# A change to a kernel

A Trainium2 kernel in raw Bass. Each change is traced through the code before it is run; then its result is given, and at the end why.

## The inputs

From the reference program:

~~~python
kernel_name = 'mk_gnn_resnorm_d4_gnn_r8_10d1a4'
~~~

The reference program's inputs, by name, type and shape:

~~~text
x: float32 [1250, 512]
src: int32 [21250]
dst: int32 [21250]
edge_attr_512: float32 [21250, 512]
L0_gnn_W1: float32 [512, 512]
L0_gnn_b1: float32 [512]
L0_gnn_W2: float32 [512, 512]
L0_gnn_b2: float32 [512]
L1_gnn_W1: float32 [512, 256]
L1_gnn_b1: float32 [256]
L1_gnn_W2: float32 [256, 512]
L1_gnn_b2: float32 [512]
L2_gnn_W: float32 [512, 512]
L2_gnn_b: float32 [512]
L3_gnn_W1: float32 [512, 512]
L3_gnn_b1: float32 [512]
L3_gnn_W2: float32 [512, 512]
L3_gnn_b2: float32 [512]
L3_gnn_gamma: float32 [512]
L3_gnn_beta: float32 [512]
~~~

## The kernel

This version passes the check below. Parts that the changes do not touch are left out, as marked.

~~~python
from contextlib import ExitStack
import concourse.bass as bass
from concourse import mybir
F32 = mybir.dt.float32
F32R = mybir.dt.float32r
BF16 = mybir.dt.bfloat16
F16 = mybir.dt.float16
I32 = mybir.dt.int32
ALU = mybir.AluOpType
ACT = mybir.ActivationFunctionType
AX = mybir.AxisListType
P = 128
N = 1250
D = 512
DH = 256
E = 21250
KC = D // P
NT = (N + P - 1) // P
TAIL = N - (NT - 1) * P
TPG = 4
GE = P * TPG
NG = (E + GE - 1) // GE
LAST = E - (NG - 1) * GE
LAST_P, LAST_R = divmod(LAST - P * 2, 2)
W = 38
NCODE = NT * W
CH = 418
CS = CH - 2
NCH = 3
CUTS = [(0, CH), (CH, 2 * CS + 2), (2 * CS + 2, N)]
BLOCK_SPAN = 7
BE = 256
NB = GE // BE
EW = 32
RING = 9
# ... lines 36 to 42 stand in the diff
CSTEP = 180
NODE_CUTS = [0] + [CSTEP * (i + 1) - 24 for i in range(6)] + [N]
NCUT = len(NODE_CUTS) - 1
CGROUPS = NG // NCUT
CMAX = max(b - a for a, b in zip(NODE_CUTS, NODE_CUTS[1:]))
# ... lines 48 to 50 left out
assert CS * (NCH - 1) + CH == N and NCODE <= 512 and NG == 2 + NT * HOTS and NG % 2 == 0 and NB * EW * 2 == P and CGROUPS * NCUT == NG
assert BLOCK_SPAN * GE + 1 <= 4096 and BE < LAST < GE and (TPG * 2 + 3) * NG <= 512
def rows(j):
    return P if j < NT - 1 else TAIL
def gnn_kernel(nc, x, src, dst, edge_attr, w01, b01, w02, b02, w11, b11, w12, b12, w2, b2,
               w31, b31, w32, b32, gamma, beta, out, x3_dram):
    with ExitStack() as ctx:
# ... lines 58 to 62 left out
        def at(name, shape, dtype, offset):
            return nc.alloc_sbuf_tensor_at(name, shape, dtype, offset=offset)
        def sb(name, shape, dtype):
            size = 2 if dtype in (BF16, F16) else 4
            n = 1
            for s in shape[1:]:
                n *= s
            return at(name, shape, dtype, place(n * size))
        def sem(name):
            return ctx.enter_context(nc.semaphore(name))
        xn = sb("xn", [P, NT, D], F32)
# ... lines 74 to 78 left out
        w12_s = sb("w12_s", [P, DH // P, D], F32)
        w2_at = cursor[0]
        w2_s = sb("w2_s", [P, KC, D], F32)
        w01_s, w02_s = (at(n, [P, KC, D], F32, r_w + i * KC * D * 4) for i, n in enumerate(("w01_s", "w02_s")))
        w31_s, w32_s = (at(n, [P, KC, D], F32, r_w + i * KC * D * 4) for i, n in enumerate(("w31_s", "w32_s")))
        counts = at("counts", [P, NT, N], F32R, r_c)
        countsT = at("countsT", [P, NT, N], F32R, r_a)
        counts_x = at("counts_x", [P, NT, N], F32, r_c)
        countsT_x = at("countsT_x", [P, NT, N], F32, r_a)
        def f32(ap):
            return ap if ap.dtype == F32 else ap.bitcast(F32)
        def diagonal_of(c):
            main = c[:, :, :].rearrange("p j n -> p (j n)")[:, 0:(NT - 1) * (N + P)].rearrange("p (j r) -> p j r", r=N + P)[:, :, 0:P]
            return main, c[:, NT - 1, (NT - 1) * P:N]
        xT0 = at("xT0", [P, KC, N], F32, r_z)
        u_hi = at("u_hi", [P, NT, D], F32R, r_h)
        a = r_a
        hot_code = at("hot_code", [P, HOTS, TPG, NCODE], BF16, a); a += HOTS * TPG * NCODE * 2
# ... lines 97 to 107 stand in the diff
        a = max(a, r_a + (KC * N * 4 + 2 * CH * 4 + 31) // 32 * 32)
        u_lo = at("u_lo", [P, NT, D], F32R, a)
        h1_hi0 = at("h1_hi0", [P, KC, N], F32R, r_z)
        h1_lo0 = at("h1_lo0", [P, KC, N], F32R, r_a)
        h1_f0 = at("h1_f0", [P, 2, CH], F32, r_a + KC * N * 4)
        w02_hi = at("w02_hi", [P, KC, D], F32R, r_w)
        w02_lo = at("w02_lo", [P, KC, D], F32R, r_w + KC * D * 4)
        row = {}
        for n in ("dst_i", "src_i"):
            row[n] = at("row_" + n, [NG, GE], I32, row_at); row_at += GE * 4
        for n in ("dst", "src"):
            row[n] = at("row_" + n, [NG, GE], F32, row_at); row_at += GE * 4
        base_row = at("base_row", [NG, 1 + NB, P], F32, row_at); row_at += (1 + NB) * P * 4
        assert row_at <= r_a + NT * N * 4
        fixc_dst = at("fixc_dst", [P, N], BF16, r_a)
        fixc_src = at("fixc_src", [P, P], BF16, r_a + 2 * TPG * NCODE * 2)
# ... lines 124 to 149 left out
        assert (XRING + RING_C) * TPG * D <= NT * N and (RING - RING_C) * TPG * D <= NT * N
        fix_hot = at("fix_hot", [P, N], F32, r_c + 2 * TPG * D * 4)
        ident = sb("ident", [P, P], F32)
        b02_b = sb("b02_b", [P, D], F32)
        b11_b = sb("b11_b", [P, DH], F32)
        b12_b = sb("b12_b", [P, D], F32)
        b2_b = sb("b2_b", [P, D], F32)
        cols = sb("cols", [P, 5, KC], F32)
        tabT = sb("tabT", [P, TPG * 2 + 1 + NB, NG], F32)
        relwT = sb("relwT", [P, TPG, NG], F32)
# ... lines 160 to 165 stand in the diff
        h1 = at("h1", [P, KC, CMAX], F32, w2_at + 2 * D * 4)
        assert 2 * D + KC * CMAX <= KC * D
        base_i = sb("base_i", [1, 1 + NB, NG], I32)
        gap = sb("gap", [1, 2 * NG - 1 + NG - BLOCK_SPAN + NCUT - 1], F32)
        flag3 = sb("flag3", [1, 4], F32)
        bad_col = sb("bad_col", [P, 1], F32)
        flag_i = sb("flag_i", [1, 1], I32)
        eps_s = sb("eps_s", [P, 1], F32)
        one_s = sb("one_s", [P, 1], F32)
# ... lines 175 to 177 left out
        stats = sb("stats", [P, 2, 6], F32)
        mv = sb("mv", [P, 2, 2], F32)
        std = sb("std", [P, 2], F32)
        rstd = sb("rstd", [P, 2], F32)
        nmr = sb("nmr", [P, 2], F32)
        deg = sb("deg", [P, 4, NT], F32)
        degt = sb("degt", [P, 4, NT], F32)
        bn_st = sb("bn_st", [P, KC, NCUT, 6], F32)
        bn_mv = sb("bn_mv", [P, KC, 2], F32)
# ... lines 187 to 193 stand in the diff
        bias_loaded = sem("bias_loaded")
        cols_loaded = sem("cols_loaded")
        consts = sem("consts")
        counts_set = sem("counts_set")
        row_pad = sem("row_pad")
        prep = sem("prep")
# ... lines 200 to 206 stand in the diff
        hot_ready, lo_ready, cnt_done, cnt_added = sem("hot_ready"), sem("lo_ready"), sem("cnt_done"), sem("cnt_added")
        fixc_hot, fixc_done, fixc_added = sem("fixc_hot"), sem("fixc_done"), sem("fixc_added")
        diag_added, diag_taken = sem("diag_added"), sem("diag_taken")
        agg_done = [sem(f"agg_done{i}") for i in range(3)]
        agg_evac = [sem(f"agg_evac{i}") for i in range(3)]
# ... lines 212 to 236 left out
        def node_rows(t):
            return t[0:(NT - 1) * P, :].rearrange("(j p) d -> p j d", p=P)
        def w_view(t):
            return t.rearrange("(k p) n -> p k n", p=P)
        def feature_cols(t):
            return t.rearrange("(c p) -> p c", p=P)
        def ea_rows(g):
            return edge_attr[g * GE:(g + 1) * GE, :].rearrange("(b p r) d -> p b (r d)", b=NB, r=2)
        def at_chunk(q):
            return CGROUPS * q + CGROUPS + 3
        def act_lo(g):
            return range(TPG - ACT_LOS[g % HOTS], TPG)
        def halves(i):
# ... lines 250 to 267 stand in the diff
                sp.dma_start(t[:, :], b.partition_broadcast(P)).then_inc(bias_loaded, 16)
            sp.dma_start(w11_s[:, :, :], w_view(w11)).then_inc(w1_loaded, 16)
            sp.dma_start(w12_s[:, :, :], w_view(w12)).then_inc(w1_loaded, 16)
            sp.dma_start(w2_s[:, :, :], w_view(w2)).then_inc(w2_loaded, 16)
            for i, b in enumerate((b31, b32, gamma, beta)):
                sp.dma_start(cols[:, 1 + i, :], feature_cols(b), allow_slow_non_contiguous=True).then_inc(cols_loaded, 16)
            sp.wait_ge(g_ready, NT)
            sp.dma_start(w31_s[:, :, :], w_view(w31)).then_inc(w3_loaded, 16)
            sp.dma_start(w32_s[:, :, :], w_view(w32)).then_inc(w3_loaded, 16)
            sp.wait_ge(agg_done[2], NCH * KC)
            def load(g):
                s = g % RING
                if g >= RING:
                    sp.wait_ge(scat_done, g - RING + 1)
                if g < NG - 1:
                    sp.dma_start(ea[s][:, :, :].rearrange("p (b r) d -> p b (r d)", b=NB), ea_rows(g)).then_inc(ea_loaded[s], 16)
                    return
                e0 = g * GE
                sp.dma_start(ea[s][:, 0:2, :].rearrange("p r d -> p (r d)"),
                             edge_attr[e0:e0 + BE, :].rearrange("(p r) d -> p (r d)", r=2)).then_inc(ea_loaded[s], 16)
                sp.dma_start(ea[s][0:LAST_P, 2:4, :].rearrange("p r d -> p (r d)"),
                             edge_attr[e0 + BE:e0 + BE + 2 * LAST_P, :].rearrange("(p r) d -> p (r d)", r=2)).then_inc(ea_loaded[s], 16)
# ... lines 290 to 292 left out
            for j in range(NT):
                sp.wait_ge(x_ready, 2 * NT + j + 1)
                sp.dma_start(x3_dram[j * P:j * P + rows(j), :], xn[0:rows(j), j, :]).then_inc(x3_stored, 16)
            sp.wait_ge(y_done, 3 * NT)
            for g in range(early, NG):
                load(g)
            for j in range(NT):
                sp.wait_ge(x_ready, 3 * NT + j + 1)
                sp.dma_start(out[j * P:j * P + rows(j), :], xn[0:rows(j), j, :]).then_inc(out_stored, 16)
            sp.wait_ge(x3_stored, 16 * NT)
            sp.wait_ge(out_stored, 16 * NT)
        @block.gpsimd
        def _(pool):
            pool.memset(ident[:, :], 0.0).then_inc(consts, 1)
            pool.wait_ge(consts, 1)
            pool.affine_select(out=ident[:, :], in_=ident[:, :], compare_op=ALU.not_equal, fill=1.0, base=0,
                               pattern=[[-1, P]], channel_multiplier=1).then_inc(consts, 1)
# ... lines 310 to 320 stand in the diff
                if g >= HOTS:
                    pool.wait_ge(cnt_done, g - HOTS + 1)
                for r in range(act_lo(g)[0]):
                    ins = pool.tensor_scalar(hot_lo[:, slot, r, :], iota_n[:, 0:P], src_loT[:, r, g:g + 1], None, ALU.is_equal)
                ins.then_inc(lo_ready, 1)
# ... lines 326 to 328 left out
            pool.tensor_tensor(w02_lo[:, :, :], w02_s[:, :, :], w02_hi[:, :, :].bitcast(F32), ALU.subtract).then_inc(w02_split, 1)
            pool.wait_ge(bias_loaded, 64)
            for j in range(NT):
                pool.tensor_tensor(xn[0:rows(j), j, :], xn[0:rows(j), j, :], b02_b[0:rows(j), :], ALU.add).then_inc(xb_ready[0], 1)
            pool.wait_ge(w11_split, 1)
            pool.tensor_tensor(w11_lo[:, :, :], w11_s[:, :, :], w11_hi[:, :, :].bitcast(F32), ALU.subtract).then_inc(w11_split, 1)
            for j in range(NT):
                pool.wait_ge(g_relu, j + 1)
                pool.tensor_tensor(g_lo[0:rows(j), j, :], g_f[0:rows(j), j % 4, :], g_hi[0:rows(j), j, :].bitcast(F32),
                                   ALU.subtract).then_inc(g_ready, 1)
            for j in range(NT):
                pool.wait_ge(xs_done, j + 1)
                pool.tensor_tensor(xs_lo[0:rows(j), j, :], xs_f[0:rows(j), j % 2, :], xs_hi[0:rows(j), j, :].bitcast(F32),
                                   ALU.subtract).then_inc(xs_ready, 1)
            pool.wait_ge(w2_split, 1)
            pool.tensor_tensor(w2_lo[:, :, :], w2_s[:, :, :], w2_hi[:, :, :].bitcast(F32), ALU.subtract).then_inc(w2_split, 1)
            for j in range(NT):
                pool.tensor_tensor(xn[0:rows(j), j, :], xn[0:rows(j), j, :], b2_b[0:rows(j), :], ALU.add).then_inc(xb_ready[2], 1)
# ... lines 347 to 350 left out
            with pool.If(irregular > 0):
                def fix_load(g, r, attrs):
                    n = g * TPG + r
                    pool.tensor_copy(idx4[:, 0, 0:1], srcT_i[:, r:r + 1, bass.ds(g, 1)].rearrange("p a b -> p (a b)")).then_inc(fix_idx, 1)
                    pool.wait_ge(fix_idx, n + 1)
                    pool.sem_inc(idx_seen, 1)
                    pool.indirect_dma_start(out=xg[:, 0, 0, :], out_offset=None, in_=x3_dram[:, :],
                                            in_offset=bass.IndirectOffsetOnAxis(ap=idx4[:, 0, 0:1], axis=0)).then_inc(fix_x, 16)
# ... lines 359 to 363 left out
                for r in range(TPG):
                    e0 = (NG - 1) * GE + r // 2 * BE
                    fix_load(NG - 1, r, edge_attr[e0 + r % 2:min(e0 + BE, E):2, :])
            def gather(g):
                slot = g % XRING
                for r in range(TPG):
                    if g >= XRING:
                        pool.wait_ge(add_done, TPG * (g - XRING) + r + 1)
                    pool.indirect_dma_start(out=xg[:, slot, r, :], out_offset=None, in_=x3_dram[:, :],
                                            in_offset=bass.IndirectOffsetOnAxis(ap=srcT_i[:, r, g:g + 1], axis=0)).then_inc(xg_loaded[slot][r], 16)
            for g in range(NG):
                gather(g)
        @block.scalar
        def _(act):
            def evac_T(n, j, dst_t):
                act.wait_ge(xT_done, n + 1)
                act.copy(dst_t[:, :, P * j:P * j + rows(j)],
# ... lines 381 to 391 stand in the diff
                if g >= HOTS:
                    act.wait_ge(cnt_done, g - HOTS + 1)
                for i, r in enumerate(act_lo(g)):
                    act.activation(hot_abs[:, slot, i, :], iota_n[:, 0:P], ACT.Abs, bias=src_loT[:, r, g:g + 1], scale=-1.0).then_inc(abs_ready, 1)
                for i, r in enumerate(act_lo(g)):
                    abs_made[0] += 1
                    act.wait_ge(abs_ready, abs_made[0])
                    ins = act.activation(hot_lo[:, slot, r, :], hot_abs[:, slot, i, :], ACT.Relu, bias=one_s[:, 0:1], scale=-1.0)
                ins.then_inc(act_lo_ready, 1)
            def evac_u(j):
                act.wait_ge(u_done, j + 1)
                act.copy(u_hi[0:rows(j), j, :], ps[0:rows(j), 2 + j % 2, :]).then_inc(u_evac, 1)
# ... lines 404 to 411 stand in the diff
                    for cc in range(nc_):
                        act.wait_ge(agg_done[layer], i * nc_ + cc + 1)
                        emit(cc, bass.ds(i * CS, CH))
            act.wait_ge(u_done, NT)
            act.wait_ge(w02_loaded, 16)
            act.copy(w02_hi[:, :, :], w02_s[:, :, :]).then_inc(w02_split, 1)
# ... lines 418 to 421 left out
            act.copy(w11_hi[:, :, :], w11_s[:, :, :]).then_inc(w11_split, 1)
# ... lines 423 to 425 left out
            def norm_and_turn(cT):
                for j in range(NT - 1):
                    sqrt_var(j)
                for t in range(3 * NT):
                    j, q = divmod(t, 3)
                    act.wait_ge(t_done, t + 1)
                    n0, n1 = 4 * P * q, min(4 * P * (q + 1), N)
                    act.copy(cT[0:rows(j), j, n0:n1], ps[0:rows(j), t % 4, 0:n1 - n0]).then_inc(t_evac, 1)
# ... lines 434 to 457 left out
            evac_agg(1, DH // P, lambda cc, n: act.copy(z1T[:, cc, n], ps[:, cc, 0:CH]).then_inc(agg_evac[1], 1))
            act.wait_ge(deg_step, 5)
            act.activation(degt[:, 3, :], degt[:, 2, :], ACT.Sqrt).then_inc(deg_sq, 1)
            def scale_x(j):
# ... lines 462 to 467 left out
                act.activation(xs_hi[0:rows(j), j, :], xn[0:rows(j), j, :], ACT.Copy, scale=deg[0:rows(j), 1, j:j + 1]).then_inc(xs_done, 1)
# ... lines 469 to 475 left out
            act.copy(w2_hi[:, :, :], w2_s[:, :, :]).then_inc(w2_split, 1)
            evac_agg(2, KC, lambda cc, n: act.copy(z2_hi[:, cc, n], ps[:, cc, 0:CH]).then_inc(z2_hi_ready, 1))
# ... lines 478 to 485 left out
            act.copy(hT[:, :, :], x3T[:, :, :]).then_inc(x3_copied, 1)
# ... lines 487 to 489 left out
            def evac_pair(m):
# ... lines 491 to 493 left out
                act.copy(zn[:, m % 2, :], ps[:, 4 + m % 2, :]).then_inc(zn_ready, 1)
# ... lines 495 to 512 left out
            for cc in range(KC):
                ins = act.activation(shift_d[:, cc, :], ident[:, :], ACT.Identity, scale=bn_t[:, 3, cc:cc + 1])
            ins.then_inc(hn_ready, 1)
            def normalise(j):
                act.wait_ge(nmr_ready, j + 1)
                act.activation(xn[0:rows(j), j, :], xn[0:rows(j), j, :], ACT.Identity, bias=nmr[0:rows(j), j % 2:j % 2 + 1],
                               scale=rstd[0:rows(j), j % 2:j % 2 + 1]).then_inc(x_ready, 1)
# ... lines 520 to 523 left out
            normalise(NT - 1)
        @block.vector
        def _(dve):
            steps = [0]
            def step(ins):
# ... lines 529 to 563 stand in the diff
                cut1, cut2 = NG + NG - 1, NG + NG - 1 + NG - BLOCK_SPAN
                dve.tensor_tensor(gap[:, 0:NG], hi_b, lo_b, ALU.subtract)
                dve.tensor_tensor(gap[:, NG:cut1], lo_b[:, 1:NG], hi_b[:, 0:NG - 1], ALU.subtract)
                dve.scalar_tensor_tensor(out=gap[:, cut1:cut2], in0=base[:, BLOCK_SPAN:NG], scalar=float(-W),
                                         in1=base[:, 0:NG - BLOCK_SPAN], op0=ALU.add, op1=ALU.subtract)
                step(dve.tensor_tensor(gap[:, cut2:cut2 + NCUT - 1], lo_b[:, CGROUPS:NG:CGROUPS],
                                       iota_n[0:1, NODE_CUTS[1]:NODE_CUTS[NCUT - 1] + 1:CSTEP], ALU.subtract))
                step(dve.tensor_reduce(flag3[:, 0:1], gap[:, :], AX.X, ALU.min))
            def join_flags():
                dve.wait_ge(bad_turned, 1)
                step(dve.tensor_reduce(flag3[:, 1:2], ps[0:1, 0, 0:P], AX.X, ALU.add))
                step(dve.tensor_scalar(flag3[:, 2:3], flag3[:, 1:2], float(E), None, ALU.is_lt))
# ... lines 576 to 589 stand in the diff
                if g + 2 < NG:
                    code_hots(g + 2)
                dve.wait_ge(cnt_done, g + 1)
                if g:
                    dve.wait_ge(cnt_added, g)
                win = counts[:, :, bass.ds(base, W)]
                dve.tensor_tensor(win, ps[:, 4 + g % HOTS, 0:NCODE].rearrange("p (h w) -> p h w", h=NT), f32(win), ALU.add).then_inc(cnt_added, 1)
            def low_u(j):
                dve.wait_ge(u_evac, j + 1)
# ... lines 599 to 605 stand in the diff
                    low_u(g // HOTS - 1)
                if g == FLAG_AT:
                    edge_windows()
                if g == FLAG_AT + 1:
                    order_flags()
                if g == FLAG_AT + 3:
# ... lines 612 to 614 left out
            def diagonal(c, op, done):
                for d, i in zip(diagonal_of(c), (ident[:, :].unsqueeze(1).to_broadcast([P, NT - 1, P]), ident[:, 0:TAIL])):
                    dve.tensor_tensor(d, f32(d), i, op).then_inc(done, 1)
            def low_h0(c):
                for n in range(NCH * KC):
                    i, cc = divmod(n, KC)
                    nodes = slice(i * CS, i * CS + CH)
                    dve.wait_ge(h1_hi0_ready, n + 1)
                    dve.tensor_scalar(h1_f0[:, n % 2, :], ps[:, cc, 0:CH], cols[:, 0, cc:cc + 1], 0.0, ALU.add, ALU.max).then_inc(h1_f0_ready, 1)
                    dve.wait_ge(h1_f0_ready, n + 1)
                    dve.tensor_tensor(h1_lo0[:, cc, nodes], h1_f0[:, n % 2, :], h1_hi0[:, cc, nodes].bitcast(F32),
                                      ALU.subtract).then_inc(agg_evac[0], 1)
                    if n < NT:
                        ins = dve.tensor_reduce(deg[:, 0, n:n + 1], f32(c[:, n, :]), AX.X, ALU.add)
                    if n == NT - 1:
                        ins.then_inc(deg_step, 1)
            def in_degrees(c, cT):
                dve.tensor_reduce(deg[:, 2, 0:NT - 1], f32(cT[:, 0:NT - 1, :]), AX.X, ALU.add).then_inc(deg_step, 1)
                dve.tensor_reduce(deg[0:TAIL, 2, NT - 1:NT], f32(cT[0:TAIL, NT - 1, :]), AX.X, ALU.add).then_inc(deg_step, 1)
                diagonal(c, ALU.subtract, diag_taken)
            dve.memset(deg[:, :, :], 1.0)
            dve.memset(degt[:, :, :], 1.0).then_inc(deg_set, 1)
            dve.wait_ge(deg_set, 1)
# ... lines 638 to 659 stand in the diff
            with dve.Else():
                low_h0(counts)
            dve.wait_ge(deg_step, 1)
            dve.tensor_scalar(degt[:, 0, :], deg[:, 0, :], -1.0, 1.0, ALU.add, ALU.max).then_inc(deg_step, 1)
            def ln_begin(n, j, y_sum):
                dve.wait_ge(y_done, n + 1)
                y_sum(xn[0:rows(j), j, :], ps[0:rows(j), 4 + n % 2, :]).then_inc(y_read, 1)
                dve.wait_ge(y_read, n + 1)
                dve.bn_stats(stats[0:rows(j), n % 2, :], xn[0:rows(j), j, :]).then_inc(ln_step, 1)
                dve.wait_ge(ln_step, 2 * n + 1)
                dve.bn_aggr(mv[0:P if j < NT - 1 else TAIL, n % 2, :], stats[0:rows(j), n % 2, :]).then_inc(ln_step, 1)
            def ln_finish(n, j):
# ... lines 672 to 674 left out
                dve.tensor_scalar(xn[0:rows(j), j, :], xn[0:rows(j), j, :], mv[0:rows(j), n % 2, 0:1], rstd[0:rows(j), n % 2:n % 2 + 1],
                                  ALU.subtract, ALU.mult).then_inc(x_ready, 1)
# ... lines 677 to 686 left out
            def hidden_in(j):
                dve.wait_ge(x1_hi_ready, j + 1)
                dve.tensor_tensor(x1_lo[:, j % XTILES, :, 0:rows(j)], ps[:, j % 2, :].rearrange("p (c n) -> p c n", c=KC)[:, :, 0:rows(j)],
                                  x1_hi[:, j % XTILES, :, 0:rows(j)].bitcast(F32), ALU.subtract).then_inc(xT_evac, 1)
            def hidden_out(j):
# ... lines 692 to 694 left out
                dve.tensor_tensor(g_f[0:rows(j), j % 4, :], ps[0:rows(j), 2 + j % 2, 0:DH], b11_b[0:rows(j), :], ALU.add).then_inc(g_read, 1)
                dve.wait_ge(xT_done, NT + j + 1)
                dve.scalar_tensor_tensor(out=xn[0:rows(j), j, :], in0=b12_b[0:rows(j), :], scalar=deg[0:rows(j), 0, j:j + 1],
                                         in1=xn[0:rows(j), j, :], op0=ALU.mult, op1=ALU.add).then_inc(xb_ready[1], 1)
# ... lines 699 to 713 left out
            dve.tensor_scalar(degt[:, 2, :], deg[:, 2, :], -1.0, 1.0, ALU.add, ALU.max).then_inc(deg_step, 1)
# ... lines 715 to 717 left out
            with dve.Fori(0, NCH) as i:
                for cc in range(KC):
                    nodes = bass.ds(i * CS, CH)
                    dve.wait_ge(z2_hi_ready, i * KC + cc + 1)
                    dve.tensor_tensor(z2_lo[:, cc, nodes], ps[:, cc, 0:CH], z2_hi[:, cc, nodes].bitcast(F32),
                                      ALU.subtract).then_inc(agg_evac[2], 1)
# ... lines 724 to 729 left out
            with dve.If(irregular > 0):
                with dve.Fori(0, NG) as g:
                    for rr in range(TPG):
# ... lines 733 to 736 left out
                        else:
                            dve.wait_ge(fix_x, g * (16 * TPG) + 16 * (rr + 1))
                            dve.wait_ge(fix_e, g * (16 * TPG) + 16 * (rr + 1))
                        dve.tensor_tensor(xg[:, 0, 0, :], xg[:, 0, 0, :], xg[:, 1, 0, :], ALU.add).then_inc(fix_msg, 1)
                        dve.wait_ge(fix_msg, n * 2 + 1)
                        dve.tensor_scalar(xg[:, 0, 0, :], xg[:, 0, 0, :], 0.0, None, ALU.max)
                        dve.tensor_scalar(fix_hot[:, :], iota_n[:, :],
                                          tabT[:, rr:rr + 1, bass.ds(g, 1)].rearrange("p a b -> p (a b)"), None,
                                          ALU.is_equal).then_inc(fix_msg, 1)
                        for cc in range(KC):
                            dve.wait_ge(fix_done, n * KC + cc + 1)
                            for q, (n0, n1) in enumerate(CUTS):
                                ins = dve.tensor_tensor(x3T[:, cc, n0:n1], ps[:, q, 0:n1 - n0], x3T[:, cc, n0:n1], ALU.add)
                            ins.then_inc(fix_added, 1)
                            dve.wait_ge(fix_added, n * KC + cc + 2)
                dve.memset(base_i[:, 1:1 + NB, :], N - EW).then_inc(win_cleared, 1)
                dve.memset(relwT[:, :, :], -1.0).then_inc(win_cleared, 1)
                dve.wait_ge(win_cleared, 2)
            dve.memset(ones_s[:, :], 1.0).then_inc(ones_set, 1)
            def add_rows(g):
                s, slot = g % RING, g % XRING
                dve.wait_ge(ea_loaded[s], 16 * (g // RING + 1) + 16 * (g == NG - 1))
                for r in range(TPG):
                    dve.wait_ge(xg_loaded[slot][r], 16 * (g // XRING + 1))
                    dve.tensor_tensor(ea[s][:, r, :], ea[s][:, r, :], xg[:, slot, r, :], ALU.add).then_inc(add_done, 1)
                if g >= RING:
                    dve.wait_ge(scat_done, g - RING + 1)
                dve.tensor_tensor(hot_w[:, s, :, :], iota_n[:, 0:EW].unsqueeze(1).to_broadcast([P, TPG, EW]),
                                  relwT[:, :, g:g + 1].to_broadcast([P, TPG, EW]), ALU.is_equal).then_inc(win_ready, 1)
            def add_pair(m):
# ... lines 767 to 769 left out
                for j in range(4):
# ... lines 771 to 773 left out
                    dve.tensor_tensor(win, win, ps[:, 6 + m % 2, :].rearrange("p (c w) -> p c w", c=KC)[:, :, EW * j:EW * j + EW],
                                      ALU.add).then_inc(win_added, 1)
            def add_chunk(q, cc):
                n0, n1 = NODE_CUTS[q], NODE_CUTS[q + 1]
                n = q * KC + cc
                dve.wait_ge(h2_done, n + 1)
                dve.scalar_tensor_tensor(out=hT[:, cc, n0:n1], in0=ps[:, cc % 2, 0:n1 - n0], scalar=cols[:, 2, cc:cc + 1],
                                         in1=hT[:, cc, n0:n1], op0=ALU.add, op1=ALU.add).then_inc(h2_ready, 1)
# ... lines 782 to 801 left out
            dve.tensor_tensor(bn_t[:, 2, :], bn_t[:, 1, :], cols[:, 3, :], ALU.mult).then_inc(bn_calc, 1)
            dve.wait_ge(bn_calc, 2)
            dve.tensor_tensor(bn_t[:, 1, :], bn_mv[:, :, 0:1].rearrange("p c a -> p (c a)"), bn_t[:, 2, :], ALU.mult).then_inc(bn_calc, 1)
            dve.wait_ge(bn_calc, 3)
            dve.tensor_tensor(bn_t[:, 3, :], cols[:, 4, :], bn_t[:, 1, :], ALU.subtract).then_inc(bn_ready, 1)
            dve.tensor_tensor(scale_d[:, :, :], ident[:, :].unsqueeze(1).to_broadcast([P, KC, P]),
                              bn_t[:, 2, :].unsqueeze(2).to_broadcast([P, KC, P]), ALU.mult).then_inc(hn_ready, 1)
            def ln_scale(j):
# ... lines 810 to 815 left out
                dve.scalar_tensor_tensor(out=nmr[0:rows(j), j % 2:j % 2 + 1], in0=mv[0:rows(j), j % 2, 0:1], scalar=-1.0,
                                         in1=rstd[0:rows(j), j % 2:j % 2 + 1], op0=ALU.mult, op1=ALU.mult).then_inc(nmr_ready, 1)
# ... lines 818 to 823 left out
        def _(pe):
            def transpose_x(n, j, src_t, ready):
                ready(j)
                if n >= 2:
                    pe.wait_ge(xT_evac, n - 1)
                for cc in range(KC):
                    ins = pe.transpose(ps[:, n % 2, P * cc:P * cc + rows(j)], src_t[0:rows(j), j, P * cc:P * cc + P],
# ... lines 831 to 848 stand in the diff
                pe.wait_ge(lo_ready, g + 1)
                pe.wait_ge(act_lo_ready, g + 1)
                if g >= HOTS:
                    pe.wait_ge(cnt_added, g - HOTS + 1)
                for r in range(TPG):
                    ins = pe.matmul(ps[:, 4 + slot, 0:NCODE], hot_lo[:, slot, r, :], hot_code[:, slot, r, :],
                                    start=(r == 0), stop=(r == TPG - 1))
                ins.then_inc(cnt_done, 1)
            count_group(0)
# ... lines 858 to 863 stand in the diff
                for k in range(KC):
                    g = HOTS * j + k + 2
                    count_group(g)
                    if g == FLAG_AT + 2:
                        pe.wait_ge(bad_ready, 1)
                        pe.wait_ge(xT_evac, NT)
                        pe.transpose(ps[0:1, 0, 0:P], bad_col[:, :], ident[:, :]).then_inc(bad_turned, 1)
                    ins = pe.matmul(ps[0:rows(j), 2 + j % 2, :], xT0[:, k, P * j:P * j + rows(j)], w01_s[:, k, :],
                                    start=(k == 0), stop=(k == KC - 1))
                ins.then_inc(u_done, 1)
            pe.wait_ge(flag_ready, 1)
# ... lines 875 to 890 stand in the diff
                    for m, (part, j) in enumerate(pairs):
                        if cc == 0 and part is parts[0]:
                            pe.wait_ge(ready, j + 1)
                        ins = pe.matmul(ps[:, cc, 0:CH], part[0:rows(j), j, P * cc:P * cc + P], rhs[0:rows(j), j, n],
                                        start=(m == 0), stop=(m == len(pairs) - 1))
                    ins.then_inc(agg_done[layer], 1)
                def chunks(parts, rhs):
                    with pe.Fori(0, NCH) as i:
                        for cc in range(blocks):
                            pe.wait_ge(agg_evac[layer], i * blocks + cc + 1)
                            job(parts, rhs, cc, bass.ds(i * CS, CH))
# ... lines 902 to 946 left out
            for j in range(NT):
                transpose_x(NT + j, j, xn, lambda j: pe.wait_ge(x_ready, j + 1))
# ... lines 949 to 959 left out
            for j in range(NT):
                project([(z2_hi, w2_hi), (z2_hi, w2_lo), (z2_lo, w2_hi)], KC, j, 2 * NT + j)
                if j >= TLAG:
                    transpose_x(2 * NT + j - TLAG, j - TLAG, xn, lambda j: pe.wait_ge(x_ready, 2 * NT + j + 1))
            for j in range(NT - TLAG, NT):
                transpose_x(2 * NT + j, j, xn, lambda j: pe.wait_ge(x_ready, 2 * NT + j + 1))
# ... lines 966 to 1000 left out
            def pre_chunk(q, f):
                n0, n1 = NODE_CUTS[q], NODE_CUTS[q + 1]
# ... lines 1003 to 1064 left out
~~~

## The check

Each version is built for the chip and then run in the instruction-level simulator with its race detector on. The run must end, and the outputs must be finite and agree with the reference within bounds. A version can fail by a data race, a semaphore race, a deadlock, NaN or inf, wrong values, a read of memory that it has not written, or a refusal by the build. The simulator fills memory that was never written with NaN and refuses most reads of bytes that still belong to an earlier tile.

## Change 1, to the kernel above

~~~diff
--- before.py
+++ after.py
@@ -36,7 +36,9 @@
 RING_C = 3
 HOTS = 4
 XRING = 3
-FLAG_AT = 24
+ROWS_A = 32
+Z_POOL, Z_DVE, Z_ACT = 2, 4, 8
+FLAG_AT = 34
 ACT_LOS = (2, 1, 2, 1)
 NPAIR = NG // 2
 LATE = 9
@@ -97,11 +99,8 @@
         hot_lo = at("hot_lo", [P, HOTS, TPG, P], BF16, a); a += HOTS * TPG * P * 2
         codeT = at("codeT", [P, TPG, NG], F32, a); a += NG * TPG * 4
         src_loT = at("src_loT", [P, TPG, NG], F32, a); a += NG * TPG * 4
-        hiT = at("hiT", [P, TPG, NG], F32, a); a += NG * TPG * 4
         relT = at("relT", [P, TPG, NG], F32, a); a += NG * TPG * 4
         ltT = at("ltT", [P, TPG, NG], F32, a); a += NG * TPG * 4
-        validT = at("validT", [P, TPG, NG], F32, a); a += NG * TPG * 4
-        loT_i = at("loT_i", [P, TPG, NG], I32, a); a += NG * TPG * 4
         hiT_i = at("hiT_i", [P, TPG, NG], I32, a); a += NG * TPG * 4
         row_at = a
         hot_abs = at("hot_abs", [P, HOTS, 2, P], BF16, a); a += HOTS * 2 * P * 2
@@ -160,6 +159,7 @@
         srcT_i = sb("srcT_i", [P, TPG, NG], I32)
         idx4 = sb("idx4", [P, XRING, TPG], I32)
         iota_n = sb("iota_n", [P, N], F16)
+        iota_c = sb("iota_c", [P, NCODE], F16)
         hot_w = at("hot_w", [P, RING, TPG, EW], F32, w11_at)
         assert RING * TPG * EW <= 3 * D and w11_at + 4 * D * 4 <= w2_at
         zn = at("zn", [P, 2, D], F32, w2_at)
@@ -187,7 +187,7 @@
         bn_t = sb("bn_t", [P, 4, KC], F32)
         assert cursor[0] <= nc.sbuf_usable_end, cursor[0] - nc.sbuf_usable_end
         ps = ctx.enter_context(nc.psum_tensor("ps", [P, 8, 512], F32))
-        rows_loaded = sem("rows_loaded")
+        rows_loaded = {n: sem("rows_loaded_" + n) for n in ("dst_i", "src_i")}
         x_loaded = [sem(f"x_loaded{i}") for i in range(4)]
         w01_loaded, w02_loaded = sem("w01_loaded"), sem("w02_loaded")
         w1_loaded, w2_loaded, w3_loaded = sem("w1_loaded"), sem("w2_loaded"), sem("w3_loaded")
@@ -200,7 +200,7 @@
         rows_ready, src_cast = sem("rows_ready"), sem("src_cast")
         bad_ready, bad_turned, flag_ready = sem("bad_ready"), sem("bad_turned"), sem("flag_ready")
         idx_done = sem("idx_done")
-        idx_ready = sem("idx_ready")
+        idx_ready, base_cast = sem("idx_ready"), sem("base_cast")
         xT_done, xT_evac = sem("xT_done"), sem("xT_evac")
         u_done, u_evac, u_ready = sem("u_done"), sem("u_evac"), sem("u_ready")
         abs_ready, act_lo_ready = sem("abs_ready"), sem("act_lo_ready")
@@ -250,18 +250,20 @@
             return 2 * i, 2 * i + 1
         def chunk_ready(q):
             return 4 * min(CGROUPS // 2 * (q + 1), NPAIR)
+        def load_rows(queue, name, t):
+            for a, b in ((0, ROWS_A), (ROWS_A, NG - 1)):
+                queue.dma_start(row[name][a:b, :], t[a * GE:b * GE].rearrange("(g e) -> g e", e=GE)).then_inc(rows_loaded[name], 16)
+            queue.dma_start(row[name][NG - 1:NG, 0:LAST], t[(NG - 1) * GE:E].rearrange("(a e) -> a e", a=1)).then_inc(rows_loaded[name], 16)
         block = ctx.enter_context(nc.Block())
         @block.sync
         def _(sp):
             sp.wait_ge(row_pad, 2)
-            for n, t in (("dst_i", dst), ("src_i", src)):
-                sp.dma_start(row[n][0:NG - 1, :], t[0:(NG - 1) * GE].rearrange("(g e) -> g e", e=GE)).then_inc(rows_loaded, 16)
-                sp.dma_start(row[n][NG - 1:NG, 0:LAST],
-                             t[(NG - 1) * GE:E].rearrange("(a e) -> a e", a=1)).then_inc(rows_loaded, 16)
-            for i in range(3):
+            load_rows(sp, "dst_i", dst)
+            sp.dma_start(xn[:, 0:3, :], node_rows(x)[:, 0:3, :]).then_inc(x_loaded[0], 16)
+            sp.dma_start(w01_s[:, :, :], w_view(w01)).then_inc(w01_loaded, 16)
+            for i in range(1, 3):
                 sp.dma_start(xn[:, 3 * i:3 * i + 3, :], node_rows(x)[:, 3 * i:3 * i + 3, :]).then_inc(x_loaded[i], 16)
             sp.dma_start(xn[0:TAIL, NT - 1, :], x[(NT - 1) * P:N, :]).then_inc(x_loaded[3], 16)
-            sp.dma_start(w01_s[:, :, :], w_view(w01)).then_inc(w01_loaded, 16)
             sp.dma_start(cols[:, 0, :], feature_cols(b01), allow_slow_non_contiguous=True).then_inc(cols_loaded, 16)
             sp.dma_start(w02_s[:, :, :], w_view(w02)).then_inc(w02_loaded, 16)
             for t, b in ((b02_b, b02), (b11_b, b11), (b12_b, b12), (b2_b, b2)):
@@ -310,11 +312,11 @@
             pool.iota(iota_n[:, :], [[1, N]], base=0, channel_multiplier=0, allow_small_or_imprecise_dtypes=True).then_inc(consts, 1)
             pool.memset(eps_s[:, :], EPS).then_inc(consts, 1)
             pool.memset(one_s[:, :], 1.0).then_inc(consts, 1)
-            pool.memset(f32(counts[:, :, :]), 0.0).then_inc(counts_set, 1)
-            pool.wait_ge(counts_set, 1)
-            diag_main, diag_tail = diagonal_of(counts)
-            pool.tensor_copy(f32(diag_main), ident[:, :].unsqueeze(1).to_broadcast([P, NT - 1, P])).then_inc(counts_set, 1)
-            pool.tensor_copy(f32(diag_tail), ident[:, 0:TAIL]).then_inc(counts_set, 1)
+            pool.memset(f32(counts[:, 0:Z_POOL, :]), 0.0).then_inc(counts_set, 1)
+            pool.iota(iota_c[:, :], [[1, NCODE]], base=1, channel_multiplier=0, allow_small_or_imprecise_dtypes=True).then_inc(consts, 1)
+            pool.wait_ge(src_cast, 1)
+            pool.memset(f32(counts[:, Z_ACT:NT, :]), 0.0).then_inc(counts_set, 1)
+            pool.wait_ge(consts, 6)
             pool.wait_ge(idx_ready, 1)
             def lo_hots(g):
                 slot = g % HOTS
@@ -381,11 +383,17 @@
                          ps[:, n % 2, :].rearrange("p (c n) -> p c n", c=KC)[:, :, 0:rows(j)]).then_inc(xT_evac, 1)
             for layer, blocks in enumerate((KC, DH // P, KC)):
                 act.sem_inc(agg_evac[layer], blocks)
-            act.wait_ge(rows_loaded, 64)
-            act.copy(row["src"][:, :], row["src_i"][:, :]).then_inc(src_cast, 1)
-            for j in range(NT):
-                evac_T(j, j, xT0)
+            act.wait_ge(row_pad, 2)
+            load_rows(act, "src_i", src)
             act.wait_ge(consts, 5)
+            zeros = one_s[:, 0:1].to_broadcast([P, N])
+            for j in range(Z_DVE, Z_ACT):
+                ins = act.activation(f32(counts[:, j, :]), zeros, ACT.Copy, scale=0.0)
+            ins.then_inc(counts_set, 1)
+            act.wait_ge(counts_set, 4)
+            diag_main, diag_tail = diagonal_of(counts)
+            act.copy(f32(diag_main), ident[:, :].unsqueeze(1).to_broadcast([P, NT - 1, P])).then_inc(counts_set, 1)
+            act.copy(f32(diag_tail), ident[:, 0:TAIL]).then_inc(counts_set, 1)
             abs_made = [0]
             def act_hots(g):
                 slot = g % HOTS
@@ -404,8 +412,13 @@
             act.wait_ge(idx_ready, 1)
             for g in range(NG):
                 act_hots(g)
-                if g % HOTS == 2 and g > 2:
-                    evac_u(g // HOTS - 1)
+                j, k = divmod(g - 2, HOTS)
+                if g < 2:
+                    evac_T(g, g, xT0)
+                elif k == 1 and j + 2 < NT:
+                    evac_T(j + 2, j + 2, xT0)
+                if k == 0 and j > 0:
+                    evac_u(j - 1)
             evac_u(NT - 1)
             def evac_agg(layer, nc_, emit):
                 with act.Fori(0, NCH) as i:
@@ -529,35 +542,39 @@
                 steps[0] += 1
                 ins.then_inc(prep, 1)
                 dve.wait_ge(prep, steps[0])
-            dve.memset(row["dst_i"][:, :], -1).then_inc(row_pad, 1)
-            dve.memset(row["src_i"][:, :], 0).then_inc(row_pad, 1)
-            dve.wait_ge(rows_loaded, 64)
+            dve.memset(row["dst_i"][ROWS_A:NG, BE:GE], -1).then_inc(row_pad, 1)
+            dve.memset(row["src_i"][ROWS_A:NG, BE:GE], 0).then_inc(row_pad, 1)
+            dve.memset(f32(counts[:, Z_POOL:Z_DVE, :]), 0.0).then_inc(counts_set, 1)
+            dve.wait_ge(rows_loaded["dst_i"], 48)
             step(dve.tensor_copy(row["dst"][:, :], row["dst_i"][:, :]))
             first = row["dst"][:, 0:1].to_broadcast([NG, P])
             dve.tensor_scalar(base_row[:, 0, :], first, float(N - W), 0.0, ALU.min, ALU.max)
             dve.tensor_scalar(base_row[:, 1, :], first, float(N - EW), 0.0, ALU.min, ALU.max)
             dve.tensor_scalar(base_row[:, 2, :], row["dst"][:, BE:BE + 1].to_broadcast([NG, P]), float(N - EW), 0.0,
                               ALU.min, ALU.max).then_inc(rows_ready, 1)
+            dve.wait_ge(rows_loaded["src_i"], 48)
+            dve.tensor_copy(row["src"][:, :], row["src_i"][:, :]).then_inc(src_cast, 1)
             dve.wait_ge(idx_done, 1)
             dve.tensor_copy(srcT_i[:, :, :], ps[:, 5, TPG * NG:2 * TPG * NG].rearrange("p (t g) -> p t g", t=TPG))
             step(dve.tensor_copy(tabT[:, :, :], ps[:, 5, 0:(2 * TPG + 1 + NB) * NG].rearrange("p (t g) -> p t g", g=NG)))
             dstT, base_b, base2_b = tabT[:, 0:TPG, :], tabT[:, 2 * TPG:2 * TPG + 1, :], tabT[:, 2 * TPG + 1:2 * TPG + 1 + NB, :]
-            dve.tensor_scalar(loT_i[:, :, :], srcT_i[:, :, :], P - 1, None, ALU.bitwise_and)
+            srcT = tabT[:, TPG:2 * TPG, :]
             step(dve.tensor_scalar(hiT_i[:, :, :], srcT_i[:, :, :], P.bit_length() - 1, None, ALU.logical_shift_right))
-            dve.tensor_copy(src_loT[:, :, :], loT_i[:, :, :]).then_inc(idx_ready, 1)
-            dve.tensor_copy(base_i[:, :, :], tabT[0:1, 2 * TPG:2 * TPG + 1 + NB, :])
-            dve.tensor_copy(hiT[:, :, :], hiT_i[:, :, :])
-            step(dve.tensor_tensor(relT[:, :, :], dstT, base_b.to_broadcast([P, TPG, NG]), ALU.subtract))
-            step(dve.tensor_scalar(ltT[:, :, :], relT[:, :, :], float(W), None, ALU.is_lt))
-            dve.scalar_tensor_tensor(out=codeT[:, :, :], in0=hiT[:, :, :], scalar=float(W), in1=relT[:, :, :], op0=ALU.mult, op1=ALU.add)
-            step(dve.scalar_tensor_tensor(out=validT[:, :, :], in0=relT[:, :, :], scalar=0.0, in1=ltT[:, :, :], op0=ALU.is_ge, op1=ALU.mult))
-            step(dve.scalar_tensor_tensor(out=codeT[:, :, :], in0=codeT[:, :, :], scalar=1.0, in1=validT[:, :, :], op0=ALU.add, op1=ALU.mult))
-            step(dve.tensor_scalar(codeT[:, :, :], codeT[:, :, :], -1.0, None, ALU.add))
+            dve.scalar_tensor_tensor(out=src_loT[:, :, :], in0=hiT_i[:, :, :], scalar=float(-P), in1=srcT,
+                                     op0=ALU.mult, op1=ALU.add).then_inc(idx_ready, 1)
+            step(dve.scalar_tensor_tensor(out=relT[:, :, :], in0=dstT, scalar=1.0, in1=base_b.to_broadcast([P, TPG, NG]),
+                                          op0=ALU.add, op1=ALU.subtract))
+            step(dve.scalar_tensor_tensor(out=codeT[:, :, :], in0=hiT_i[:, :, :], scalar=float(W), in1=relT[:, :, :],
+                                          op0=ALU.mult, op1=ALU.add))
+            step(dve.scalar_tensor_tensor(out=codeT[:, :, :], in0=relT[:, :, :], scalar=1.0, in1=codeT[:, :, :], op0=ALU.is_ge, op1=ALU.mult))
+            step(dve.scalar_tensor_tensor(out=codeT[:, :, :], in0=relT[:, :, :], scalar=float(W), in1=codeT[:, :, :],
+                                          op0=ALU.is_le, op1=ALU.mult))
             def edge_windows():
                 step(dve.tensor_tensor(relwT[:, :, :].rearrange("p (b r) g -> p b r g", b=NB), dstT.rearrange("p (b r) g -> p b r g", b=NB),
                                        base2_b.unsqueeze(2).to_broadcast([P, NB, 2, NG]), ALU.subtract))
-                step(dve.scalar_tensor_tensor(out=ltT[:, :, :], in0=relwT[:, :, :], scalar=0.0, in1=validT[:, :, :], op0=ALU.is_ge, op1=ALU.mult))
+                step(dve.scalar_tensor_tensor(out=ltT[:, :, :], in0=relwT[:, :, :], scalar=0.0, in1=codeT[:, :, :], op0=ALU.is_ge, op1=ALU.mult))
                 step(dve.scalar_tensor_tensor(out=ltT[:, :, :], in0=relwT[:, :, :], scalar=float(EW), in1=ltT[:, :, :], op0=ALU.is_lt, op1=ALU.mult))
+                step(dve.tensor_scalar(ltT[:, :, :], ltT[:, :, :], 1.0, None, ALU.is_ge))
                 dve.tensor_reduce(bad_col[:, :], ltT[:, :, :].rearrange("p t g -> p (t g)"), AX.X, ALU.add).then_inc(bad_ready, 1)
             def order_flags():
                 lo_b, hi_b, base = (tabT[0:1, 2 * TPG + i, :] for i in (1, 2, 0))
@@ -576,14 +593,13 @@
                 step(dve.scalar_tensor_tensor(out=flag3[:, 3:4], in0=flag3[:, 0:1], scalar=0.0, in1=flag3[:, 2:3],
                                               op0=ALU.is_lt, op1=ALU.max))
                 dve.tensor_copy(flag_i[:, :], flag3[:, 3:4]).then_inc(flag_ready, 1)
-            dve.wait_ge(consts, 5)
-            dve.wait_ge(counts_set, 3)
+            dve.wait_ge(consts, 6)
             def code_hots(g):
                 slot = g % HOTS
                 if g >= HOTS:
                     dve.wait_ge(cnt_done, g - HOTS + 1)
                 for r in range(TPG):
-                    ins = dve.tensor_scalar(hot_code[:, slot, r, :], iota_n[:, 0:NCODE], codeT[:, r, g:g + 1], None, ALU.is_equal)
+                    ins = dve.tensor_scalar(hot_code[:, slot, r, :], iota_c[:, :], codeT[:, r, g:g + 1], None, ALU.is_equal)
                 ins.then_inc(hot_ready, 1)
             def add_counts(g):
                 base = dve.value_load(base_i[0:1, 0, g:g + 1], min_val=0, max_val=N - W)
@@ -599,7 +615,10 @@
                 dve.tensor_tensor(u_lo[0:rows(j), j, :], ps[0:rows(j), 2 + j % 2, :], u_hi[0:rows(j), j, :].bitcast(F32),
                                   ALU.subtract).then_inc(u_ready, 1)
             code_hots(0)
+            dve.tensor_copy(base_i[:, :, :], tabT[0:1, 2 * TPG:2 * TPG + 1 + NB, :]).then_inc(base_cast, 1)
             code_hots(1)
+            dve.wait_ge(base_cast, 1)
+            dve.wait_ge(counts_set, 6)
             for g in range(NG):
                 add_counts(g)
                 if g % HOTS == 2 and g > 2:
@@ -638,22 +657,19 @@
             irregular = dve.value_load(flag_i[0:1, 0:1], min_val=0, max_val=1)
             with dve.If(irregular > 0):
                 dve.memset(counts_x[:, :, :], 0.0).then_inc(counts_set, 1)
-                dve.wait_ge(counts_set, 4)
-                with dve.Fori(0, NG) as g:
-                    for rr in range(TPG):
-                        dve.tensor_scalar(fixc_dst[:, :], iota_n[:, :],
-                                          tabT[:, rr:rr + 1, bass.ds(g, 1)].rearrange("p a b -> p (a b)"), None, ALU.is_equal)
-                        for h in range(NT):
-                            n = (g * TPG + rr) * NT + h
-                            dve.tensor_scalar(fixc_src[:, 0:rows(h)], iota_n[:, P * h:P * h + rows(h)],
-                                              tabT[:, TPG + rr:TPG + rr + 1, bass.ds(g, 1)].rearrange("p a b -> p (a b)"), None,
-                                              ALU.is_equal).then_inc(fixc_hot, 1)
-                            dve.wait_ge(fixc_done, n + 1)
-                            for q, (n0, n1) in enumerate(CUTS):
-                                ins = dve.tensor_tensor(counts_x[0:rows(h), h, n0:n1], ps[0:rows(h), 4 + q, 0:n1 - n0],
-                                                        counts_x[0:rows(h), h, n0:n1], ALU.add)
-                            ins.then_inc(fixc_added, 1)
-                            dve.wait_ge(fixc_added, n + 2)
+                dve.wait_ge(counts_set, 7)
+                ends = tabT[:, 0:2 * TPG, :].rearrange("p t g -> p (t g)")
+                with dve.Fori(0, TPG * NG) as t:
+                    dve.tensor_scalar(fixc_dst[:, :], iota_n[:, :], ends[:, bass.ds(t, 1)], None, ALU.is_equal)
+                    for h in range(NT):
+                        dve.tensor_scalar(fixc_src[:, 0:rows(h)], iota_n[:, P * h:P * h + rows(h)],
+                                          ends[:, bass.ds(t + TPG * NG, 1)], None, ALU.is_equal).then_inc(fixc_hot, 1)
+                        dve.wait_ge(fixc_done, t * NT + h + 1)
+                        for q, (n0, n1) in enumerate(CUTS):
+                            ins = dve.tensor_tensor(counts_x[0:rows(h), h, n0:n1], ps[0:rows(h), 4 + q, 0:n1 - n0],
+                                                    counts_x[0:rows(h), h, n0:n1], ALU.add)
+                        ins.then_inc(fixc_added, 1)
+                        dve.wait_ge(fixc_added, t * NT + h + 2)
                 diagonal(counts_x, ALU.add, diag_added)
                 dve.wait_ge(diag_added, 2)
                 low_h0(counts_x)
@@ -831,18 +847,21 @@
                                        ident[0:rows(j), 0:rows(j)])
                 ins.then_inc(xT_done, 1)
             pe.wait_ge(consts, 2)
-            for j in range(NT):
-                transpose_x(j, j, xn, lambda j: pe.wait_ge(x_loaded[j // 3], 16))
             pe.wait_ge(rows_ready, 1)
-            pe.wait_ge(src_cast, 1)
-            for k, name in enumerate(("dst", "src")):
-                for r in range(TPG):
-                    at_k = (k * TPG + r) * NG
-                    pe.transpose(ps[:, 5, at_k:at_k + NG], row[name][:, r // 2 * BE + r % 2:(r // 2 + 1) * BE:2], ident[0:NG, 0:NG])
+            for r in range(TPG):
+                pe.transpose(ps[:, 5, r * NG:(r + 1) * NG], row["dst"][:, r // 2 * BE + r % 2:(r // 2 + 1) * BE:2], ident[0:NG, 0:NG])
             for i in range(1 + NB):
                 at_k = (2 * TPG + i) * NG
-                ins = pe.transpose(ps[:, 5, at_k:at_k + NG], base_row[:, i, :], ident[0:NG, 0:NG])
+                pe.transpose(ps[:, 5, at_k:at_k + NG], base_row[:, i, :], ident[0:NG, 0:NG])
+            pe.wait_ge(src_cast, 1)
+            for r in range(TPG):
+                at_k = (TPG + r) * NG
+                ins = pe.transpose(ps[:, 5, at_k:at_k + NG], row["src"][:, r // 2 * BE + r % 2:(r // 2 + 1) * BE:2], ident[0:NG, 0:NG])
             ins.then_inc(idx_done, 1)
+            def turn_x(j):
+                transpose_x(j, j, xn, lambda j: pe.wait_ge(x_loaded[j // 3], 16))
+            turn_x(0)
+            turn_x(1)
             def count_group(g):
                 slot = g % HOTS
                 pe.wait_ge(hot_ready, g + 1)
@@ -858,6 +877,8 @@
             count_group(1)
             pe.wait_ge(w01_loaded, 16)
             for j in range(NT):
+                if j + 2 < NT:
+                    turn_x(j + 2)
                 pe.wait_ge(xT_evac, j + 1)
                 if j >= 2:
                     pe.wait_ge(u_ready, j - 1)
@@ -875,16 +896,14 @@
             irregular = pe.value_load(flag_i[0:1, 0:1], min_val=0, max_val=1)
             with pe.If(irregular > 0):
                 pe.sem_inc(fixc_added, 1)
-                with pe.Fori(0, NG) as g:
-                    for r in range(TPG):
-                        for h in range(NT):
-                            n = (g * TPG + r) * NT + h
-                            pe.wait_ge(fixc_hot, n + 1)
-                            pe.wait_ge(fixc_added, n + 1)
-                            for q, (n0, n1) in enumerate(CUTS):
-                                ins = pe.matmul(ps[0:rows(h), 4 + q, 0:n1 - n0], fixc_src[:, 0:rows(h)], fixc_dst[:, n0:n1],
-                                                start=True, stop=True)
-                            ins.then_inc(fixc_done, 1)
+                with pe.Fori(0, TPG * NG) as t:
+                    for h in range(NT):
+                        pe.wait_ge(fixc_hot, t * NT + h + 1)
+                        pe.wait_ge(fixc_added, t * NT + h + 1)
+                        for q, (n0, n1) in enumerate(CUTS):
+                            ins = pe.matmul(ps[0:rows(h), 4 + q, 0:n1 - n0], fixc_src[:, 0:rows(h)], fixc_dst[:, n0:n1],
+                                            start=True, stop=True)
+                        ins.then_inc(fixc_done, 1)
             def aggregate(layer, blocks, high, low, adj_r, adj, ready, adj_ready, adj_x_ready):
                 def job(parts, rhs, cc, n):
                     pairs = [(part, j) for j in range(NT) for part in parts]
~~~

### Trace

1. The diff, hunk by hunk.
 - Constants: `ROWS_A = 32`, the `Z_*` cuts 2, 4, 8, and `FLAG_AT` from 24 to 34.
 - Layout in `r_a`: `hiT`, `validT` and `loT_i` go, so `row_at`, `hot_abs` and `u_lo` move.
 - New `iota_c` [P, 380] F16.
 - `rows_loaded` becomes two semaphores; `base_cast` is new.
 - `load_rows`: three DMAs per index array, dst on SP, src on ACT. SP loads x 0:3 and `w01_s` earlier.
 - Pool: clears `counts` 0:2 and 8:10, writes `iota_c`, waits for `src_cast`.
 - ACT: clears `counts` 4:8, writes the diagonal, and interleaves `evac_T` (banks 0, 1) and `evac_u` (banks 2, 3) with the hots.
 - DVE: smaller pads, clears `counts` 2:4, casts src, new code arithmetic, later `base_i`.
 - Irregular path: one loop over `TPG * NG`.
 - PE: transpose order on bank 5, `turn_x` interleaved.

2. Constants. E = 21250 gives NG = 42 and LAST = 21250 − 41·512 = 258, so LAST_P = 1. These agree with `NG == 2 + NT * HOTS`.

3. Do the smaller pads leave unwritten bytes? The cast reads all [42, 512] of `dst_i`. Rows 0–31 and 32–40 come whole from two DMAs, and row 41 has columns 0–257 from the third. The memset `[ROWS_A:NG, BE:GE]` covers rows 32–41, columns 256–511, so columns 258–511 of row 41 hold −1. Both queues run `wait_ge(row_pad, 2)` before their DMAs, which orders the overlap. Each array has its own semaphore, and 3·16 = 48 is the full total, so no partial count can satisfy the wait.

4. Layout. `hot_code` takes 4·4·380·2 = 12160 B, `hot_lo` 4096, and five tables of 672 take 3360, so `row_at` = r_a + 19616. `hot_abs` (2048 B) covers exactly `dst_i`. Its end, 21664, is below the max term, so `u_lo` starts at 23360 and overlaps the tail of `src_i`, plus `dst`, `src` and `base_row` (to 29344). Can those still be in use? ACT writes `hot_abs` after `idx_ready`, which DVE raises after casting `dst_i`. DVE writes `u_lo` after `idx_done`, which follows the last PE transpose, and after its own `src_i` cast. `h1_f0` ends at 23344, below `u_lo`. No overlap is live.

5. SBUF growth is 768 B for `iota_c`, whose 760 B are rounded up to a multiple of 32. The total cannot be formed because the lines with the other sizes are left out.

6. Clearing `counts`. Pool gives two increments, DVE one, and ACT one on the last of four activations: 4. ACT waits for 4, writes the two diagonal pieces, and reaches 6. The earlier three activations carry no increment, but ScalarE is strict FIFO as the Trainium skill's PSUM page states, and the fourth's completion is waited for. The fifth and sixth increments exist only after the wait for 4, so neither threshold can be met by another mix. DVE's `wait_ge(counts_set, 6)` stands before `add_counts(0)`. The irregular memset makes 7, as waited.
 The source `one_s[:, 0:1]` is the fifth `consts` increment (ident 1, 2; iota 3; eps 4; one 5), and ACT waits for 5. Copy with scale 0.0 gives 0. `diag_main` spans 9·1378 = 12402 of 12500 elements and is in bounds.

7. Can the start deadlock? Pool's second memset needs `src_cast`, which DVE raises after src arrives. ACT issues those DMAs before its wait for 4. DVE reaches `src_cast` without needing ACT compute or PE. PE then completes `idx_done`, and DVE raises `idx_ready`. The chain has no cycle.

8. Bank 5. PE transposes dst to columns 0–167, bases to 336–461, then after `src_cast` src to 168–335, and the last one raises `idx_done`. PE completes in program order, so it covers all. DVE reads bank 5 only after that. `count_group(1)` rewrites bank 5 only after `hot_ready`, which DVE raises after the stepped `tabT` copy.

9. The codes. `relT` = dst + 1 − base. `codeT` = hi·38 + relT, zeroed unless 1 ≤ relT ≤ 38, so valid codes are 1..380 and match `iota_c` with base 1, exact in F16. A pad has relT = −base ≤ 0, hence 0 (or −0), which matches nothing. `src_loT` = src − 128·hi, small integers exact in fp32. Each dependent operation is behind a `step`. `edge_windows` multiplies by the code rather than a 0/1 flag; does the sum then miscount? The added `is_ge 1.0` step turns every positive code into 1 before the reduce, so the count is again compared with E correctly.

10. `base_i` is cast after `code_hots(0)`; the first `value_load` follows `wait_ge(base_cast, 1)`. `code_hots(0)` needs `iota_c`, closed by `wait_ge(consts, 6)`.

11. PE and ACT interleave. PE: `turn_x(0)`, `turn_x(1)`, groups 0 and 1, then at j=0 `turn_x(2)` waits `xT_evac` ≥ 1. ACT raises it at g=0 and again at g=1; at g=3 it evacuates x2.
 Middle, j=5: `turn_x(7)` waits for 6, given by `evac_T(5)` at g=15, which needs only `cnt_done` 12, while PE has finished 22 groups. ACT `evac_T(7)` at g=23 waits `xT_done` 8, already issued, with hots 22 and 23 made first.
 End: `evac_T(9)` at g=31; `evac_u(8)` falls at g=38 and `evac_u(9)` after the loop. `evac_u(j-1)` at g=4j+2 waits for `u_done` j, whose last group is 4j+1, already supplied.
 PE's `u_ready` ≥ j−1 comes from `low_u(j-2)` at DVE g=4j−2, which needs `cnt_done` 4j−1, already passed. No cycle.

12. Flag move. The PE wait occurs at g=36, j=8, k=2, after `count_group(36)`. `xT_evac` ≥ 10 comes from ACT g=31. `bad_ready` comes at DVE g=34 after `low_u(7)`, fed by `evac_u(7)` at ACT g=34, whose `u_done` 8 follows group 33. DVE reaches g=37 only after `cnt_done` 38, and PE issues group 37 after `bad_turned`. Bank 0 is evacuated by then. The flag checks end at g=37 < 42.

13. Transposes of `xn` now run late; does Pool's `b02_b` addition overtake them? The lines just before the `w02_lo` subtraction are left out, but the printed `w02_lo` subtraction reads `w02_hi`, which ACT makes after `act.wait_ge(u_done, NT)`. The wait tying Pool to it is not printed; the diff does not touch it.

14. Irregular loop. Flat t = r·42 + g on both engines; src sits at t + 168. Waits t·10 + h + 1 match on both sides, and `fixc_added` starts at 1 from PE's `sem_inc`, so +2 follows each addition. Banks 4–6 are as before.

15. Weighing. No fault is found. The riskiest new access is the split write of `counts` by three engines, and `dve.wait_ge(counts_set, 6)` together with ACT's wait for 4 closes it. The residue is the unformed SBUF sum and the unseen waits. The forecast is that the version should pass.

Verdict before the run: it passes the check (chance of passing: 87 in 100).

### Result

The version passed the check. It also gave the right result on a Trainium2 chip.

## Why change 1 passed

A near version failed with a data race:

~~~text
RaceCondition: Single-core race (core 0)
READ(iota_n_122) without proper synchronization with prior op WRITE(iota_n_122) which is Pool instruction #8, but this READ is only synchronized with Pool instructions through #7.
Prior Instruction I-302 :  PL Iota out=[dt.float16@iota_n_122_set:[[1250, 128], [1, 1250]]] pattern=[[1, 1250]] base=0 channel_multiplier=0  update:S[consts]++1
[cut]
~~~

From that version to this one:

~~~diff
--- before.py
+++ after.py
@@ -317,4 +317,5 @@
             pool.wait_ge(src_cast, 1)
             pool.memset(f32(counts[:, Z_ACT:NT, :]), 0.0).then_inc(counts_set, 1)
+            pool.wait_ge(consts, 6)
             pool.wait_ge(idx_ready, 1)
             def lo_hots(g):
~~~

The easiest break is on Pool. `lo_hots` reads `iota_n[:, 0:P]`, and Pool's own `pool.iota(iota_n…)` wrote it. The change removes `pool.wait_ge(counts_set, 1)`, which waited on a Pool memset issued after that iota. It likely ordered the iota in the passing kernel, at least in the checker's Pool order.

The new `pool.wait_ge(src_cast, 1)` cannot replace it, because DVE raises `src_cast` without waiting for `iota_n`. `idx_ready` depends on PE, which waits only for `consts` 2, and that covers the two `ident` instructions. DVE's own `dve.wait_ge(consts, 6)` comes after `idx_ready`.

`pool.wait_ge(consts, 6)` closes this. The printed increments are two for `ident` and one each for `iota_n`, `eps_s`, `one_s` and `iota_c`, so 6 means all have completed.

The near version lacks exactly this line. Its message names the Pool write `iota_n_122`, which increments `consts`, and a read synchronized only through Pool instruction #7, not #8. The message does not show the reading instruction; it is likely Pool's `lo_hots`, since the printed ACT and DVE reads follow waits for 5 or 6.

The deciding rule is the message's: the read needs synchronization that reaches the Pool write. The Trainium skill's GPSIMD page states a stale-read hazard only for partitions that a different core wrote; here both operands start at partition 0. No chip run of the near version is shown.

The trace in hindsight. Step 6 (the count of 4, then 6, on `counts_set`) and steps 11 and 12 carried the forecast; their numbers recount correctly. The gap is an omission: step 10 closes only DVE's `iota_c` read, and no step lists the removed `pool.wait_ge(counts_set, 1)` or Pool's own read of `iota_n`. The access named riskiest is therefore not the one the near version broke. Step 5 could not form the SBUF sum and step 13 rested on left-out waits; the pass shows that the build had space and that the checker found no race there.

To carry over. When an edit moves or drops a wait that one Pool instruction made on another, list every earlier Pool write which that wait also covered, and check that each later Pool read of those bytes still has an explicit drain before it or a wait whose increments reach back to the write.
